# A change to a kernel

A Trainium2 kernel in raw Bass. Each change is traced through the code before it is run; then its result is given, and at the end why.

## The inputs

From the reference program:

~~~python
kernel_name = 'mk_macaron_d1_jaxref_r4_c60d41'
~~~

The reference program's inputs, by name, type and shape:

~~~text
L0_attn_x: float32 [16, 512, 256]
L0_attn_Wq: float32 [256, 256]
L0_attn_bq: float32 [256]
L0_attn_Wk: float32 [256, 256]
L0_attn_bk: float32 [256]
L0_attn_Wv: float32 [256, 256]
L0_attn_bv: float32 [256]
L0_attn_W0: float32 [256, 256]
L0_attn_b0: float32 [256]
L0_ffn_W_base: float32 [256, 256]
L0_ffn_b_base: float32 [256]
L0_ffn_W_enc: float32 [8, 256, 64]
L0_ffn_b_enc: float32 [8, 64]
L0_ffn_W_dec: float32 [8, 64, 256]
L0_ffn_b_dec: float32 [8, 256]
L0_ffn_W_down: float32 [8, 256, 64]
L0_ffn_b_down: float32 [8, 64]
L0_ffn_W_up: float32 [8, 64, 256]
L0_ffn_b_up: float32 [8, 256]
L0_ffn_connected_idx: int32 [8]
~~~

## The kernel

This version passes the check below. Parts that the changes do not touch are left out, as marked.

~~~python
from contextlib import ExitStack
import numpy as np
import concourse.bass as bass
from concourse import mybir
F32 = mybir.dt.float32
FR = mybir.dt.float32r
BF16 = mybir.dt.bfloat16
I32 = mybir.dt.int32
ALU = mybir.AluOpType
ACT = mybir.ActivationFunctionType
AX = mybir.AxisListType
B, S, D = 16, 512, 256
H, HD = 16, 16
N, R = 8, 64
T = S // 128
C = D // 128
G = H // 4
NP = N // 2
EPS = 1e-5
SCALE = 1.0 / 4.0
# ... lines 21 to 24 left out
CONST = dict(ident=128, half=N, less=N, cos=C * S, sin=C * S)
def constants():
    inv = (np.float32(1.0) / np.float32(10000.0) ** (np.arange(0, D, 2, dtype=np.float32) / np.float32(D)))
    ang = np.arange(S, dtype=np.float32)[:, None] * inv.astype(np.float32)[None, :]
    d = np.arange(D)
    cos = np.cos(ang)[:, d // 2].T.reshape(C, 128, S)
    sin = (np.sin(ang)[:, d // 2].T * np.where(d % 2, 1.0, -1.0)[:, None]).reshape(C, 128, S)
    n = np.arange(N)
    half = (np.arange(128)[:, None] // R == n[None, :] % 2)
    rows = [np.eye(128), half, np.tile(n - N, (128, 1)), *cos, *sin]
    return np.concatenate([r.astype(np.float32) for r in rows], axis=1)
class Batch:
    def __init__(self, number):
        self.number, self.odd, self.third = number, number % 2, number % 3
    def __add__(self, d):
        return Batch(self.number + d)
    def __sub__(self, d):
        return self + (-d)
def final(b):
    return b.number == B - 1
def initial(b):
    return b.number == 0
def at_most_last(b):
    return Batch(B - 1) if b.number > B - 1 else b
class Signal:
    def __init__(self, sem, per, unit=1):
        self.sem, self.per, self.unit = sem, per, unit
    def at(self, b, event):
        value = (b.number * self.per + event + 1) * self.unit
        return self.sem, max(value, 0)
STEPS = 16
LAG = 5
def schedule(do, number):
    i = Batch(number)
    n, p, pp = i + 1, i - 1, i - 2
    now, new, old, older, load = (0 <= x.number < B for x in (i, n, p, pp, i + 2))
    def step(name, *args):
        if name in do:
            do[name](*args)
    def attention(s, half):
        for b, m in ((i, s), (p, s + STEPS)):
            if not 0 <= b.number < B:
                continue
            if LAG <= m < LAG + STEPS: step("s2", b, m - LAG, half)
        if now:
            step("s1", i, s, half)
            if s % 4 == 3 and half: step("ms", i, s // 4)
# ... lines 72 to 78 stand in the diff
            step("tl", n, 0, 1)
            step("en", n, 0, 0)
        if t < 3: step("en", n, 0, t + 1)
        if t == 1:
            step("zs", n, 0)
            if initial(n): step("w1")
        if 3 <= t < 7: step("gr", n, 0, t - 3)
        if t == 7:
            step("cost", n, 0)
            step("pick", n, 0)
# ... lines 89 to 94 left out
        if t == 14:
            step("st", n, 2, 1)
            step("rs", n, 2)
    def queries(t):
# ... lines 99 to 104 left out
        if t == 18:
            step("tl", n, 2, 0)
            step("tl", n, 2, 1)
        if t == 19: step("qk", n, 0)
        if t == 20:
            step("ro1", n, 0)
            step("qk", n, 1)
        if t == 21:
            step("ro2", n, 0)
            step("ro1", n, 1)
            step("va", n, 0)
        if t == 22: step("va", n, 1)
        if t == 23:
            step("ro3", n, 0)
            step("ro2", n, 1)
            step("qk", n, 2)
        if t == 24:
            step("ro3", n, 1)
            step("ro1", n, 2)
            step("qk", n, 3)
        if t == 25: step("ro2", n, 2)
        if t == 26:
            step("lift", n, 0)
            step("lift", n, 1)
            step("ro1", n, 3)
        if t == 27:
            step("ro3", n, 2)
            step("ro2", n, 3)
        if t == 29: step("ro3", n, 3)
        if t == 30: step("b0", n)
    def second_ffn(t):
# ... lines 136 to 146 left out
        if t == 17:
            step("st", p, 1, 1)
            step("rs", p, 1)
# ... lines 150 to 152 left out
        if t == 20:
            step("tr", p, 1, 0)
            step("tl", p, 1, 0)
        if t == 21:
            step("tr", p, 1, 1)
            step("tl", p, 1, 1)
        if 23 <= t < 27: step("en", p, 1, t - 23)
        if t == 24: step("zs", p, 1)
        if 27 <= t < 31: step("gr", p, 1, t - 27)
        if t == 31:
            step("cost", p, 1)
            step("pick", p, 1)
# ... lines 165 to 170 left out
    def ahead(t):
        if t == 14: step("load", i + 2)
        if t == 23: step("st", i + 2, 0, 0)
        if t == 24:
            step("st", i + 2, 0, 1)
            step("rs", i + 2, 0)
# ... lines 177 to 182 left out
        if t == 30:
            step("tl", i + 2, 0, 0)
            step("tl", i + 2, 0, 1)
        if t == 31: step("en", i + 2, 0, 0)
    for t in range(2 * STEPS):
# ... lines 188 to 199 left out
def enter(do):
    first = Batch(0)
    for name, args in (("load", ()), ("st", (0, 0)), ("st", (0, 1)), ("rs", (0,)), ("lx", (0, 0)), ("lx", (0, 1)),
                       ("tr", (0, 0)), ("tr", (0, 1))):
        if name in do:
            do[name](first, *args)
def walk(do):
    for number in range(-1, B + 2):
        schedule(do, number)
def macaron(nc, x_in, Wq, bq, Wk, bk, Wv, bv, W0, b0, W_base, b_base, W_enc, b_enc, W_dec, b_dec, W_down, b_down,
            W_up, b_up, connected_idx, const, out):
    with ExitStack() as ctx:
        def sb(name, shape, dt=F32):
            return ctx.enter_context(nc.sbuf_tensor(name, shape, dt))
        def sem(name):
            return ctx.enter_context(nc.semaphore(name))
        def sig(name, per, unit=1):
            return Signal(sem(name), per, unit)
        w_0 = sb("w_0", [128, C, D])
        w_q, w_k, w_v = ([sb(f"{n}{x}", [128, C, D], FR) for x in "hl"] for n in ("w_q", "w_k", "w_v"))
        w_eh, w_el = (sb(n, [128, C, N, R], FR) for n in ("w_eh", "w_el"))
        w_bh, w_bl = (sb(n, [128, C, D], FR) for n in ("w_bh", "w_bl"))
        wd_all = sb("wd_all", [128, C, N, R])
        wu_all = sb("wu_all", [R + 1, N, D])
        w_dh, w_dl = (sb(n, [128, C, N * R], FR) for n in ("w_dh", "w_dl"))
        gram_w = sb("gram_w", [128, NP, 128])
        wb2 = sb("wb2", [128, NP])
        benc = sb("benc", [128, NP])
        bqk = sb("bqk", [128, 2, C])
        bd_t = sb("bd_t", [R, N])
        bd_sum = sb("bd_sum", [128, N])
# ... lines 231 to 237 stand in the diff
        for name, width in CONST.items():
            v[name] = cst[:, ofs:ofs + width]
            ofs += width
        ident = v["ident"]
# ... lines 242 to 250 stand in the diff
        h = sb("h", [128, NP, S])
        sx, sxx = ([sb(f"{n}{f}", [128, C]) for f in range(2)] for n in ("sx", "sxx"))
        r = [sb(f"r{f}", [128, NP]) for f in range(2)]
        z = [sb(f"z{f}", [128, N]) for f in range(2)]
        loss = [sb(f"loss{f}", [32, N]) for f in range(2)]
        tiny = [sb(f"tiny{f}", [32, 4]) for f in range(2)]
        key = [sb(f"key{f}", [128, 2, N]) for f in range(2)]
        adapter = [sb(f"adapter{f}", [32, 1], I32) for f in range(2)]
        zt = [sb(f"zt{f}", [128, C, N]) for f in range(2)]
        wdh, wdl = ([sb(f"{n}{f}", [128, C, R], FR) for f in range(2)] for n in ("wdh", "wdl"))
        wu_mT = [sb(f"wu_mT{f}", [128, D]) for f in range(2)]
        wu = [t[0:R + 1, :] for t in wu_mT]
        mT = wu_mT[0][96:128, 0:D // 2].bitcast(BF16).rearrange("p (k q) -> p k q", k=2)
        bdn = [sb(f"bdn{f}", [R, 1]) for f in range(2)]
        mid = [sb(f"mid{f}", [R + 1, S]) for f in range(2)]
        qb = [sb(f"qb{k}", [128, S]) for k in range(2)]
        qs = sb("qs", [128, 2, S])
        parts = [sb(f"parts{k}", [128, 3, S], BF16) for k in range(2)]
        stack = [sb(f"stack{a}", [KB + 2, H, S], BF16) for a in range(2)]
        va = [sb(f"va{o}", [128, T, H, 32]) for o in range(2)]
# ... lines 271 to 278 stand in the diff
        rz = sb("rz", [128, 2, H])
        on = xn[2]
        oT = sb("oT", [128, C, S])
        scratch = [[nc.dram_tensor(f"scratch{o}{k}", [8, HD, 3, S], BF16, kind="Internal").ap() for k in range(4)]
                   for o in range(2)]
# ... lines 284 to 289 stand in the diff
            return dense_bank(b, f, x if f else 1)
        def out_bank(x):
            return early[0] if x % 2 else late
        op_full = sig("op_full", 2)
        tr_full = [sig(f"tr_full{s}", C) for s in range(3)]
        en_full = [sig(f"en_full{f}", NP) for f in range(2)]
        gr_full = [sig(f"gr_full{f}", NP) for f in range(2)]
        cost_full = [sig(f"cost_full{f}", 1) for f in range(2)]
# ... lines 298 to 301 left out
        mt_full = sig("mt_full", G)
        nt_full = sig("nt_full", T)
        ot_full = sig("ot_full", C)
        x_loaded = sig("x_loaded", 1, 16)
        stored = sig("stored", 1, 16)
        st_done = [sig(f"st_done{s}", T) for s in range(3)]
        mv_done = [sig(f"mv_done{s}", T) for s in range(3)]
        rs_done = [sig(f"rs_done{s}", 1) for s in range(3)]
# ... lines 310 to 321 stand in the diff
        sel = [sig(f"sel{f}", 4) for f in range(2)]
        mid_done = [sig(f"mid_done{f}", 1) for f in range(2)]
        up_done = [sig(f"up_done{f}", 2) for f in range(2)]
        b0_done = sig("b0_done", 1)
        qb_done = sig("qb_done", 4)
# ... lines 327 to 337 left out
        s1_full = sig("s1_full", H * T)
        mx_done = sig("mx_done", H * T)
        mxh_done = sig("mxh_done", G)
        mxl_done = sig("mxl_done", G)
        mT_done = sig("mT_done", G)
# ... lines 343 to 349 stand in the diff
        oT_done = sig("oT_done", C)
        x2_done = sig("x2_done", 2)
        passed = sem("passed")
        s_ident = sem("s_ident")
        s_enc = sem("s_enc")
# ... lines 355 to 366 left out
        w_dec = raw[:, 0:2, :].rearrange("p a (b c) -> p (a b) c", c=D)
# ... lines 368 to 370 left out
        def _(sp):
            x_view = x_in.rearrange("b (t p) d -> b p t d", p=128)
            o_view = out.rearrange("b (t p) d -> b p t d", p=128)
            def load(b):
                sp.wait_ge(*up_done[0].at(b - 1, 1))
                sp.dma_start(xin[:], x_view[b.number]).then_inc(x_loaded.sem, 16)
            def bring(signal, dst, src):
                sp.dma_start(dst, src).then_inc(signal, 16)
            enter(dict(load=load))
            with nc.allow_non_contiguous_dma(reason="small bias columns, once"):
                tables = CONST["ident"] + CONST["half"] + CONST["less"]
# ... lines 382 to 398 left out
                bring(s_rest, b0_bc[:], b0.partition_broadcast(128))
# ... lines 400 to 402 left out
            def store(b):
                sp.wait_ge(*up_done[1].at(b, 1))
                sp.dma_start(o_view[b.number], x2[:]).then_inc(stored.sem, 16)
            def maxima(b, g):
                sp.wait_ge(*mT_done.at(b, g))
                for n in range(2):
                    sp.dma_start(stack[0][KB + n:KB + n + 1, 4 * g:4 * g + 4, :].rearrange("p a (t k) -> p (a t) k", k=128),
                                 mT[16 * n:16 * n + 16, g % 2, :]).then_inc(mq_done[g % 2].sem, 16)
            def put(b, k):
                sp.wait_ge(*lo_done.at(b, k))
                sp.dma_start(scratch[b.odd][k].rearrange("h d a n -> (h d) a n"), parts[k % 2][:]).then_inc(put_done[k].sem, 16)
            def lift(b, k):
                sp.wait_ge(*put_done[k].at(b, 0))
                sp.sem_inc(passed, 1)
                sp.wait_ge(*ex_done.at(b - 1, H * T * (k // 2 + 1) // 2 - 1))
                for j, part in enumerate((Q_PARTS, K_PARTS)[k % 2]):
                    sp.dma_start(stack[k % 2][HD * j:HD * j + HD, 8 * (k // 2):8 * (k // 2) + 8, :],
                                 scratch[b.odd][k][:, :, part, :].rearrange("h d n -> d h n")).then_inc(stacked[k].sem, 16)
            walk(dict(load=load, store=store, mt=maxima, ro3=put, lift=lift))
            sp.wait_ge(*stored.at(Batch(B - 1), 0))
        @block.tensor
        def _(pe):
# ... lines 425 to 432 left out
            def s2(b, n, half):
                g, t = divmod(n, T)
                if initial(b) and n == 0 and half == 0:
                    pe.wait_ge(s_rows, 16)
                if half == 0 and t == 0:
                    pe.wait_ge(*mq_done[g % 2].at(b, g // 2))
                for a in range(2 * half, 2 * half + 2):
# ... lines 440 to 455 stand in the diff
                if g == 0:
                    pe.wait_ge(*mid_done[1].at(b - 2, 0))
                elif g == 1:
                    pe.wait_ge(*x2_done.at(b - 1, 0))
                elif g == 2:
                    pe.wait_ge(*h_done[1].at(b - 1, 0))
# ... lines 462 to 469 stand in the diff
                if s == 0:
                    pe.wait_ge(*qb_done.at(b - 1, 2 + c))
                if s == 1 and not final(b):
                    pe.wait_ge(*(xT_done[1].at(b, c - 1) if c else mT_done.at(b + 1, 1)))
                if s == 2:
                    pe.wait_ge(*(up_done[0].at(b, 1) if c else x2_done.at(b - 2, 1)))
                for t in range(T):
                    last = pe.transpose(bank[:, 128 * t:128 * t + 128], xn[s][:, t, 128 * c:128 * c + 128], ident)
                last.then_inc(tr_full[s].sem, 1)
            def encode(b, f, p):
                bank = dense_bank(b, f, p)
                late_f = f and not final(b)
                if p == 0:
                    pe.wait_ge(*xl_done[f].at(b, C - 1))
                    pe.wait_ge(*xT_done[f].at(b, C - 1))
                elif late_f or p >= 2:
                    pe.wait_ge(*h_done[f].at(b, p - (1 if late_f else 2)))
                if f and p == 1 and not final(b):
                    pe.wait_ge(*mT_done.at(b + 1, 2))
                for c in range(C):
                    for w, x in ((w_eh, xh), (w_el, xh), (w_eh, xl)):
                        last = pe.matmul(bank, w[:, c, 2 * p:2 * p + 2, :].rearrange("p n r -> p (n r)"), x[f][:, c, :],
                                         start=(c == 0 and w is w_eh and x is xh), stop=(c == C - 1 and x is xl))
                last.then_inc(en_full[f].sem, 1)
            def gram(b, f, p):
                bank = dense_bank(b, f, p)
                late_f = f and not final(b)
# ... lines 497 to 500 left out
                elif late_f or p >= 2:
                    pe.wait_ge(*r_done[f].at(b, p - (1 if late_f else 2)))
                for c in range(C):
                    for w, x in ((w_dh, xh), (w_dl, xh), (w_dh, xl)):
                        pe.matmul(bank, w[:, c, 128 * p:128 * p + 128], x[f][:, c, :],
                                  start=(c == 0 and w is w_dh and x is xh), stop=False)
                pe.matmul(bank, gram_w[:, p, :], h[:, p, :], start=False, stop=True).then_inc(gr_full[f].sem, 1)
            def cost(b, f):
# ... lines 509 to 518 stand in the diff
                    pe.wait_ge(s_rest, 16 * REST_LOADS)
                    pe.wait_ge(s_fill, 5)
                pe.wait_ge(*sel[f].at(b, 3))
                if f and not final(b):
                    pe.wait_ge(*mT_done.at(b + 1, 3))
                for c in range(C):
                    for w, x in ((wdh, xh), (wdl, xh), (wdh, xl)):
                        last = pe.matmul(bank[0:R, :], w[f][:, c, :], x[f][:, c, :], start=(c == 0 and w is wdh and x is xh),
                                         stop=(c == C - 1 and x is xl))
                last.then_inc(dn_full[f].sem, 1)
            def up(b, f, half):
                bank = up_bank(b, f, half)
                if half == 0:
                    pe.wait_ge(*mid_done[f].at(b, 0))
                    if f and b.number + 2 < B:
                        pe.wait_ge(*mT_done.at(b + 2, 0))
                else:
                    pe.wait_ge(*up_done[f].at(b, 0))
                if initial(b) and f == 0:
                    pe.wait_ge(s_split, 2)
                for t in range(2 * half, 2 * half + 2):
                    o = bank[:, D * (t % 2):D * (t % 2) + D]
                    for c in range(C):
                        for n, (x, w) in enumerate(((xh, w_bh), (xh, w_bl), (xl, w_bh))):
                            pe.matmul(o, x[f][:, c, 128 * t:128 * t + 128], w[:, c, :], start=(c == 0 and n == 0), stop=False)
                    last = pe.matmul(o, mid[f][:, 128 * t:128 * t + 128], wu[f], start=False, stop=True)
                last.then_inc(up_full[f].sem, 1)
            def project(b, k):
                bank = early[k % 2]
                if k == 0:
                    if initial(b):
                        pe.wait_ge(s_split, 3)
                    pe.wait_ge(*xl_done[2].at(b, C - 1))
                elif k >= 2:
                    pe.wait_ge(*va_done.at(b, k - 2))
                w, m = (w_q, w_k)[k % 2], k // 2
                for c in range(C):
                    for n, (y, x) in enumerate(((w[0], xh[0]), (w[1], xh[0]), (w[0], xl[0]))):
                        last = pe.matmul(bank, y[:, c, 128 * m:128 * m + 128], x[:, c, :], start=(c == 0 and n == 0),
                                         stop=(c == C - 1 and n == 2))
                last.then_inc(qk_full.sem, 1)
            def values(b, half):
                bank = early[half]
                pe.wait_ge(*qb_done.at(b, half))
                for t in range(2 * half, 2 * half + 2):
                    for c in range(C):
                        for n, (x, y) in enumerate(((xh[0], w_v[0]), (xh[0], w_v[1]), (xl[0], w_v[0]))):
                            last = pe.matmul(bank[:, D * (t % 2):D * (t % 2) + D], x[:, c, 128 * t:128 * t + 128],
                                             y[:, c, :], start=(c == 0 and n == 0), stop=(c == C - 1 and n == 2))
                last.then_inc(va_full.sem, 1)
            def natural(b, t):
# ... lines 570 to 572 left out
                elif t == 0:
                    pe.wait_ge(*raw_done.at(b, G - 1))
                    pe.wait_ge(*(up_done[1].at(b - 1, 1)))
                    if not final(b):
                        pe.wait_ge(*mT_done.at(b + 1, 0))
                elif final(b):
                    pe.wait_ge(*x2_done.at(b - 1, 1))
                elif final(b + 1):
# ... lines 581 to 583 left out
                for g in range(G):
                    last = pe.transpose(bank[:, 128 * g:128 * g + 128], raw[:, g, 128 * t:128 * t + 128], ident)
                last.then_inc(nt_full.sem, 1)
            def out_transposed(b):
                pe.wait_ge(*on_done.at(b, T - 1))
                for c in range(C):
                    bank = out_bank(c)
                    for t in range(T):
                        last = pe.transpose(bank[:, 128 * t:128 * t + 128], on[:, t, 128 * c:128 * c + 128], ident)
                    last.then_inc(ot_full.sem, 1)
            def out_project(b, half):
                bank = out_bank(half)
                pe.wait_ge(*oT_done.at(b, C - 1))
                for t in range(2 * half, 2 * half + 2):
                    for c in range(C):
                        last = pe.matmul(bank[:, D * (t % 2):D * (t % 2) + D], oT[:, c, 128 * t:128 * t + 128],
                                         w_0[:, c, :], start=(c == 0), stop=(c == C - 1))
                last.then_inc(op_full.sem, 1)
            do = dict(s1=s1, s2=s2, pv=pv, mt=maxima, tr=transposed, en=encode, gr=gram, cost=cost, dn=down,
                          up=up, qk=project, va=values, nt=natural, ot=out_transposed, op=out_project)
            pe.wait_ge(s_ident, 16)
            pe.wait_ge(s_decoder, 16 * DECODER_LOADS)
            for p in range(NP):
                for c in range(C):
                    last = pe.transpose(ps[:, c, 128 * p:128 * p + 128], w_dec[:, p, 128 * c:128 * c + 128], ident)
            last.then_inc(s_wt, 1)
            enter(do)
            pe.wait_ge(s_dec, 1)
            for p in range(NP):
# ... lines 613 to 615 left out
                for c in range(C):
                    w = raw[:, 2 + c, 128 * p:128 * p + 128]
                    last = pe.matmul(ps[:, 3, 8 * p:8 * p + N], w, bdec[:, c, :], start=(c == 0), stop=(c == C - 1))
            last.then_inc(s_wt, 1)
            pe.wait_ge(s_split, 1)
            walk(do)
        @block.scalar
# ... lines 623 to 638 stand in the diff
                if initial(b) and g == 0:
# ... lines 640 to 646 stand in the diff
                        act.wait_ge(*shifting.at(b, 1))
                    for t in range(2 * half, 2 * half + 2):
                        act.activation(xn[1][:, t, 0:D], x2[:, t, :], ACT.Identity, bias=shift[:, t, :], scale=rs[1][:, t, :])\
                           .then_inc(xn_done[1].sem, 1)
            def transposed(b, s, c):
                if s < 2:
                    if c == 0:
                        act.wait_ge(*z_step[s].at(b - 1, 4))
                        act.wait_ge(*up_done[s].at(b - 1, 1))
                        act.wait_ge(*(xl_done[0].at(at_most_last(b + 2), C - 1) if s else xl_done[1].at(b - 3, C - 1)))
# ... lines 657 to 664 stand in the diff
            def encode(b, f, p):
                if p == 0:
                    act.wait_ge(*r_done[f].at(b - 1, NP - 1))
                act.wait_ge(*(r_done[0].at(at_most_last(b + 2), NP - 1) if f else r_done[1].at(b - 3, p)))
                bank = dense_bank(b, f, p)
                act.wait_ge(*en_full[f].at(b, p))
                act.activation(h[:, p, :], bank, ACT.Relu, bias=benc[:, p:p + 1]).then_inc(h_done[f].sem, 1)
            def down(b, f):
                bank = dense_bank(b, f, 1)
# ... lines 674 to 676 left out
            def project(b, k):
                bank = early[k % 2]
# ... lines 679 to 682 left out
                act.activation(qb[k % 2][:], bank, ACT.Identity, bias=bqk[:, k % 2, k // 2:k // 2 + 1])\
                   .then_inc(qb_done.sem, 1)
            def high(b, k):
                act.wait_ge(*(put_done[k - 2].at(b, 0) if k >= 2 else put_done[k + 2].at(b - 1, 0)))
                act.wait_ge(*rope_done.at(b, k))
                act.copy(parts[k % 2][:, 0, :], qb[k % 2][:]).then_inc(hi_done.sem, 1)
            def middle(b, k):
                act.wait_ge(*rest_done.at(b, k))
                act.copy(parts[k % 2][:, 1, :], qb[k % 2][:]).then_inc(mi_done.sem, 1)
            def out_transposed(b):
                act.wait_ge(*x2_done.at(b - 1, 1))
                for c in range(C):
                    act.wait_ge(*ot_full.at(b, c))
                    act.copy(oT[:, c, :], out_bank(c)).then_inc(oT_done.sem, 1)
            do = dict(s2=s2, pv=pv, mt=maxima, lx=normalise, tr=transposed, en=encode, dn=down, qk=project,
                           ro2=high, ro3=middle, ot=out_transposed)
# ... lines 699 to 704 left out
            act.copy(w_eh[:], w_e).then_inc(s_high, 1)
            enter(do)
            walk(do)
        @block.vector
        def _(dve):
            steps = [0]
            def link(ins):
                steps[0] += 1
                ins.then_inc(s_v, 1)
                dve.wait_ge(s_v, steps[0])
            def s1(b, hd, half):
                for t in range(2 * half, 2 * half + 2):
                    e = T * (hd % 4) + t
                    dve.wait_ge(*s1_full.at(b, T * hd + t))
                    dve.tensor_reduce(mx[:, hd // 4 % 2, e:e + 1], bank1[:, t % 2, :], AX.X, ALU.max).then_inc(mx_done.sem, 1)
# ... lines 720 to 728 stand in the diff
                dve.wait_ge(*(x_loaded.at(b, 0), x2_done.at(b, half), up_done[0].at(b, half))[s])
                for t in range(2 * half, 2 * half + 2):
                    dve.bn_stats(stats[s][:, t, :], src[:, t, :]).then_inc(st_done[s].sem, 1)
                for t in range(2 * half, 2 * half + 2):
                    dve.wait_ge(*st_done[s].at(b, t))
                    dve.sem_inc(passed, 1)
                    dve.bn_aggr(mv[s][:, t, :], stats[s][:, t, :]).then_inc(mv_done[s].sem, 1)
            def normalise(b, s, half):
                if s == 1:
                    return
                src = (xin, None, x1[b.third])[s]
# ... lines 740 to 745 stand in the diff
                                             in1=rs[s][:, t, :].to_broadcast([128, D]), op0=ALU.subtract, op1=ALU.mult)\
# ... lines 747 to 753 stand in the diff
                    dve.wait_ge(*xT_done[2].at(b, c))
# ... lines 755 to 762 stand in the diff
                                         accum_out=r[f][:, p:p + 1]).then_inc(r_done[f].sem, 1)
# ... lines 764 to 770 stand in the diff
                dve.tensor_copy(loss[f][:], bank[0:32, 0:N]).then_inc(loss_done[f].sem, 1)
            def choose(b, f):
                step, t, less = pick[f], tiny[f], v["less"][0:32]
                dve.wait_ge(*loss_done[f].at(b, 0))
                dve.tensor_reduce(t[:, 0:1], loss[f][:], AX.X, ALU.min).then_inc(step.sem, 1)
                dve.wait_ge(*step.at(b, 0))
                dve.scalar_tensor_tensor(out=key[f][0:32, 0, :], in0=loss[f][:], scalar=t[:, 0:1], in1=less,
                                         op0=ALU.is_equal, op1=ALU.mult).then_inc(step.sem, 1)
# ... lines 779 to 781 left out
                dve.scalar_tensor_tensor(out=key[f][0:32, 1, :], in0=less, scalar=t[:, 1:2], in1=cidx[0:32],
                                         op0=ALU.is_equal, op1=ALU.mult).then_inc(step.sem, 1)
                dve.wait_ge(*step.at(b, 3))
                dve.tensor_reduce(t[:, 2:3], key[f][0:32, 1, :], AX.X, ALU.add).then_inc(step.sem, 1)
                dve.wait_ge(*step.at(b, 4))
                dve.tensor_copy(adapter[f][:], t[:, 2:3]).then_inc(step.sem, 1)
            def up(b, f, half):
                bank = up_bank(b, f, half)
                dve.wait_ge(*up_full[f].at(b, half))
                src, dst = ((xin, x1[b.third]), (x2, x2))[f]
                q = slice(2 * half, 2 * half + 2)
                dve.scalar_tensor_tensor(out=dst[:, q, :], in0=bank.rearrange("p (t d) -> p t d", d=D), scalar=0.5,
# ... lines 794 to 800 stand in the diff
                                  bv_bc[:].rearrange("p (h d) -> p h d", d=HD).unsqueeze(1).to_broadcast([128, 2, H, HD]),
                                  ALU.add).then_inc(va_done.sem, 1)
            def swap(b, k):
                dve.wait_ge(*qb_done.at(b, k))
                dve.sem_inc(passed, 1)
                dve.stream_shuffle(qs[:, k % 2, :], qb[k % 2][:], [e ^ 1 for e in range(32)]).then_inc(sh_done.sem, 1)
                dve.wait_ge(*sh_done.at(b, k))
                dve.tensor_tensor(qs[:, k % 2, :], qs[:, k % 2, :], v["sin"][:, S * (k // 2):S * (k // 2) + S], ALU.mult).then_inc(sin_done.sem, 1)
            def low(b, k):
                dve.wait_ge(*mi_done.at(b, k))
                dve.tensor_tensor(parts[k % 2][:, 2, :], qb[k % 2][:], parts[k % 2][:, 1, :], ALU.subtract)\
                   .then_inc(lo_done.sem, 1)
# ... lines 813 to 820 stand in the diff
                dve.wait_ge(*rz_done.at(b, t))
                dve.tensor_tensor(on[:, t, :].rearrange("p (h d) -> p h d", d=HD), rows[:, :, 0:HD],
                                  rz[:, t % 2, :].unsqueeze(2).to_broadcast([128, H, HD]), ALU.mult).then_inc(on_done.sem, 1)
            def out_project(b, half):
                if half == 0:
                    dve.wait_ge(*stored.at(b - 1, 0))
                    dve.wait_ge(*b0_done.at(b, 0))
                bank = out_bank(half)
                dve.wait_ge(*op_full.at(b, half))
                q = slice(2 * half, 2 * half + 2)
# ... lines 831 to 837 stand in the diff
                sq = key[0]
                link(dve.tensor_tensor(sq[:], bdec[:], bdec[:], ALU.mult))
                link(dve.tensor_tensor(bd_sum[:], sq[:, 0, :], sq[:, 1, :], ALU.add))
                link(dve.tensor_scalar(bd_sum[:], bd_sum[:], S / 4.0, None, ALU.mult))
                link(dve.memset(gram_w[:], 0.0))
                dve.wait_ge(s_wt, 2)
                for p in range(NP):
                    for e in range(2):
                        q = slice(R * e, R * e + R)
                        dve.tensor_scalar(wb2[q, p:p + 1], ps[q, 3, 10 * p + e:10 * p + e + 1], -1.0, None, ALU.mult)
                        dve.tensor_copy(gram_w[q, p, R * e:R * e + R], ps[q, 2, 128 * p + R * e:128 * p + R * e + R])
                link(dve.tensor_copy(power[:], power[:]))
                dve.tensor_copy(power[:], power[:]).then_inc(s_ready, 1)
                link(dve.tensor_copy(z[0][:], cidx[:].bitcast(I32)))
                link(dve.tensor_scalar(z[1][:], z[0][:], 0.0, float(N), ALU.is_lt, ALU.mult))
                link(dve.tensor_tensor(z[0][:], z[0][:], z[1][:], ALU.add))
                link(dve.tensor_scalar(cidx[:], z[0][:], 0.0, float(N - 1), ALU.max, ALU.min))
                dve.wait_ge(s_rest, 16 * REST_LOADS)
                dve.tensor_tensor(wu_all[R:R + 1], wu_all[R:R + 1],
                                  x2[R:R + 1, 0:1, :].to_broadcast([1, N, D]), ALU.add).then_inc(s_ready, 1)
            def dense_weights():
                link(dve.tensor_copy(w_bh[:], w_b))
                dve.tensor_tensor(w_bl[:], w_b, w_bh[:].bitcast(F32), ALU.subtract).then_inc(s_split, 1)
                for raw_w, w in ((q_raw, w_q), (k_raw, w_k), (v_raw, w_v)):
                    link(dve.tensor_copy(w[0][:], raw_w))
                    last = dve.tensor_tensor(w[1][:], raw_w, w[0][:].bitcast(F32), ALU.subtract)
                    if w is not w_v:
                        link(last)
                last.then_inc(s_split, 1)
            do = dict(s1=s1, ms=split_maxima, st=statistics, lx=normalise, tl=low_part, gr=gram, cost=cost, pick=choose, up=up, va=values,
                           ro1=swap, ro3=low, nt=natural,
                           op=out_project, w1=decoder_weights, w2=dense_weights)
            dve.memset(power[:], -0.5).then_inc(s_const, 1)
            enter(do)
            dve.wait_ge(s_decoder, 16 * DECODER_LOADS)
            link(dve.tensor_scalar(bdec[:], bdec[:], -2.0, None, ALU.mult))
            dve.wait_ge(s_wt, 1)
            link(dve.tensor_copy(raw[:, 2, :], ps[:, 0, :]))
            dve.tensor_copy(raw[:, 3, :], ps[:, 1, :]).then_inc(s_dec, 1)
            dve.wait_ge(s_high, 1)
            dve.tensor_tensor(w_el[:], w_e, w_eh[:].bitcast(F32), ALU.subtract).then_inc(s_split, 1)
            walk(do)
        @block.gpsimd
        def _(pool):
            def deviations(b, s):
                pool.wait_ge(*mv_done[s].at(b, T - 1))
                pool.sem_inc(passed, 1)
                pool.tensor_scalar(rs[s][:], mv[s][:, :, 1:2], EPS, None, ALU.add).then_inc(eps_done[s].sem, 1)
                pool.wait_ge(*eps_done[s].at(b, 0))
                pool.tensor_tensor(rs[s][:], rs[s][:], power[:], ALU.pow).then_inc(rs_done[s].sem, 1)
                if s == 1:
                    pool.wait_ge(*rs_done[1].at(b, 0))
                    pool.tensor_tensor(shift[:], mv[1][:, :, 0:1], rs[1][:], ALU.mult).then_inc(shifting.sem, 1)
                    pool.wait_ge(*shifting.at(b, 0))
                    pool.sem_inc(passed, 1)
                    pool.tensor_scalar(shift[:], shift[:], -1.0, None, ALU.mult).then_inc(shifting.sem, 1)
            def bias_x1(b):
                pool.wait_ge(*xn_done[2].at(b, T - 1))
                x = x1[b.third]
                pool.tensor_tensor(x[:], x[:], b0_bc[:].unsqueeze(1).to_broadcast([128, T, D]), ALU.add)\
                    .then_inc(b0_done.sem, 1)
            def low_part(b, s, c):
# ... lines 900 to 906 stand in the diff
                q = qb[k % 2]
                pool.wait_ge(*sh_done.at(b, k))
                pool.tensor_tensor(q[:], q[:], v["cos"][:, S * (k // 2):S * (k // 2) + S], ALU.mult).then_inc(cos_done.sem, 1)
                pool.wait_ge(*cos_done.at(b, k))
                pool.wait_ge(*sin_done.at(b, k))
                pool.tensor_tensor(q[:], q[:], qs[:, k % 2, :], ALU.add).then_inc(rope_done.sem, 1)
            def rest(b, k):
                q = qb[k % 2]
                pool.wait_ge(*hi_done.at(b, k))
                pool.tensor_tensor(q[:], q[:], parts[k % 2][:, 0, :], ALU.subtract).then_inc(rest_done.sem, 1)
            def offsets(b, f):
                zs = z_step[f]
                pool.wait_ge(*loss_done[f].at(b - 1, 0))
                pool.wait_ge(*xT_done[f].at(b, C - 1))
                for c in range(C):
                    pool.sem_inc(passed, 1)
                    pool.tensor_scalar(zt[f][:, c, :], bdec[:, c, :], sx[f][:, c:c + 1], None, ALU.mult).then_inc(zs.sem, 1)
                pool.wait_ge(*zs.at(b, 1))
                pool.tensor_tensor(zt[f][:, 0, :], zt[f][:, 0, :], zt[f][:, 1, :], ALU.add).then_inc(zs.sem, 1)
                pool.wait_ge(*zs.at(b, 2))
                pool.tensor_tensor(zt[f][:, 0, :], zt[f][:, 0, :], bd_sum[:], ALU.add).then_inc(zs.sem, 1)
                pool.wait_ge(*zs.at(b, 3))
                pool.sem_inc(passed, 1)
                pool.tensor_scalar(zt[f][:, 0, :], zt[f][:, 0, :], sxx[f][:, 0:1], sxx[f][:, 1:2], ALU.add, ALU.add)\
                    .then_inc(zs.sem, 1)
            def choose(b, f):
                if initial(b):
                    pool.wait_ge(s_ready, 2)
                pool.wait_ge(*pick[f].at(b, 5))
                pool.wait_ge(*up_done[f].at(b - 1, 1))
                pool.sem_inc(passed, 1)
                n = pool.value_load(adapter[f][0:1, 0:1], min_val=0, max_val=N - 1)
                w = wd_all[:, :, bass.ds(n, 1), :].rearrange("p c o r -> p c (o r)")
                pool.tensor_copy(wdh[f][:], w).then_inc(sel[f].sem, 1)
                pool.tensor_copy(bdn[f][:], bd_t[:, bass.ds(n, 1)]).then_inc(sel[f].sem, 1)
                pool.wait_ge(*sel[f].at(b, 0))
                pool.sem_inc(passed, 1)
                pool.tensor_tensor(wdl[f][:], w, wdh[f][:].bitcast(F32), ALU.subtract).then_inc(sel[f].sem, 1)
                pool.tensor_copy(wu[f], wu_all[:, bass.ds(n, 1), :].rearrange("p o d -> p (o d)")).then_inc(sel[f].sem, 1)
            do = dict(rs=deviations, tl=low_part, b0=bias_x1, ro1=rotate, ro2=rest, zs=offsets, pick=choose)
            pool.memset(minus, -1.0).then_inc(s_fill, 1)
            pool.wait_ge(s_fill, 1)
            for f in range(2):
                pool.memset(mid[f][R:R + 1, :], 1.0).then_inc(s_fill, 1)
                pool.wait_ge(s_fill, f + 2)
            for o in range(2):
                pool.memset(va[o][:, :, :, HD:2 * HD], 1.0).then_inc(s_fill, 1)
                if o == 0:
                    pool.wait_ge(s_fill, 4)
            pool.wait_ge(s_const, 1)
            enter(do)
            pool.wait_ge(s_ready, 1)
            walk(do)
# ... lines 960 to 962 left out
def kernel(**inputs):
# ... lines 964 to 967 left out
    for name, a in [(n, inputs[n]) for n in _INS] + [("const", constants())]:
        a = np.ascontiguousarray(a)
        arrays[f"in_{name}_dram"] = a
        args.append(nc.dram_tensor(f"in_{name}_dram", a.shape, mybir.dt.from_np(a.dtype), kind="ExternalInput").ap())
    args.append(nc.dram_tensor("out_0_dram", (B, S, D), F32, kind="ExternalOutput").ap())
# ... lines 973 to 975 left out
~~~

## The check

Each version is built for the chip and then run in the instruction-level simulator with its race detector on. The run must end, and the outputs must be finite and agree with the reference within bounds. A version can fail by a data race, a semaphore race, a deadlock, NaN or inf, wrong values, a read of memory that it has not written, or a refusal by the build. The simulator fills memory that was never written with NaN and refuses most reads of bytes that still belong to an earlier tile.

## Change 1, to the kernel above

~~~diff
--- before.py
+++ after.py
@@ -72,7 +72,7 @@
         for b, m in ((i, s), (p, s + STEPS)):
             if not 0 <= b.number < B:
                 continue
-            if LAG < m <= LAG + STEPS and half == (m < LAG + STEPS): step("pv", b, m - LAG - 1)
+            if LAG < m <= LAG + STEPS and (m - LAG) % 2 == 0 and half == (m < LAG + STEPS): step("pv", b, (m - LAG) // 2 - 1)
     def first_ffn(t):
         if initial(n) and t == 0:
             step("tl", n, 0, 0)
@@ -231,7 +231,6 @@
         bdec = sb("bdec", [128, C, N])
         bv_bc, b0_bc = sb("bv_bc", [128, D]), sb("b0_bc", [128, D])
         cst = sb("cst", [128, sum(CONST.values())])
-        ident_b = sb("ident_b", [128, 128], BF16)
         cidx = sb("cidx", [128, N])
         power = sb("power", [128, T, 1])
         ofs, v = 0, {}
@@ -242,9 +241,9 @@
         xin = sb("xin", [128, T, D])
         x1 = [sb(f"x1_{o}", [128, T, D]) for o in range(3)]
         x2 = sb("x2", [128, T, D])
-        xn = [sb(f"xn{s}", [128, T, D]) for s in range(3)]
+        xn = [sb(f"xn{s}", [128, T, D]) for s in range(2)]
+        xn.append(xn[0])
         whole = sb("whole", [128, C, S])
-        squares = sb("squares", [128, 2, C, S], BF16)
         xh, xl = ([sb(f"{n}{f}", [128, C, S], FR) for f in range(2)] for n in ("xh", "xl"))
         stats, mv, rs = ([sb(f"{n}{s}", [128, T, w]) for s in range(3)] for n, w in (("st", 6), ("mv", 2), ("rs", 1)))
         shift = sb("shift", [128, T, 1])
@@ -271,8 +270,10 @@
         minus = mT[0:2].rearrange("p k q -> p (k q)")
         ones = va[0][:, 0, 0, HD:HD + 1].to_broadcast([128, 32])
         mx = sb("mx", [128, 2, 4 * T])
-        mx2 = sb("mx2", [128, 2, 2, 4 * T], BF16)
-        pr = sb("pr", [128, 2, 4, S])
+        mx_id = sb("mx_id", [128, 128 + 64], BF16)
+        ident_b = mx_id[:, 32:160]
+        mx2 = [mx_id[:, 160 * o:160 * o + 32].rearrange("p (a b) -> p a b", a=2) for o in range(2)]
+        pr = sb("pr", [128, 3, 4, S])
         w_e = pr[:, 0, 0:2, :].rearrange("p c (n r) -> p c n r", r=R)
         w_b, q_raw, k_raw, v_raw = (pr[:, x // 4, x % 4, :].rearrange("p (c d) -> p c d", d=D) for x in range(2, 6))
         raw = sb("raw", [128, G, S])
@@ -284,6 +285,8 @@
         ps = ctx.enter_context(nc.psum_tensor("ps", [128, 8, 512], F32))
         bank1, bank2, bank_o = ps[:, 0:2, :], ps[:, 2:4, :], ps[:, 4, :]
         late, early = ps[:, 5, :], [ps[:, 6, :], ps[:, 7, :]]
+        def held(b, n):
+            return pr[:, (b.number * G * T + n) % 3]
         def dense_bank(b, f, x):
             return late if f == 1 and not final(b) else early[x % 2]
         def up_bank(b, f, x):
@@ -310,12 +313,12 @@
         eps_done = [sig(f"eps_done{s}", 1) for s in range(3)]
         shifting = sig("shifting", 2)
         xn_done = [sig(f"xn_done{s}", T) for s in range(3)]
-        xh_done = [sig(f"xh_done{s}", C) for s in range(2)]
         xl_done = [sig(f"xl_done{s}", C) for s in range(3)]
         xT_done = [sig(f"xT_done{s}", C) for s in range(3)]
         h_done = [sig(f"h_done{f}", NP) for f in range(2)]
         r_done = [sig(f"r_done{f}", NP) for f in range(2)]
         z_step = [sig(f"z_step{f}", 5) for f in range(2)]
+        zr_done = [sig(f"zr_done{f}", 1) for f in range(2)]
         zm_done = [sig(f"zm_done{f}", 1) for f in range(2)]
         loss_done = [sig(f"loss_done{f}", 1) for f in range(2)]
         pick = [sig(f"pick{f}", 6) for f in range(2)]
@@ -343,7 +346,7 @@
         mq_done = [sig(f"mq_done{k}", G // 2, 32) for k in range(2)]
         s2_full = sig("s2_full", H * T)
         ex_done = sig("ex_done", H * T)
-        pv_done = sig("pv_done", G * T)
+        pv_done = sig("pv_done", G * T // 2)
         raw_done = sig("raw_done", G)
         rz_done = sig("rz_done", T)
         on_done = sig("on_done", T)
@@ -440,16 +443,18 @@
                     pe.wait_ge(*ex_done.at(b, 4 * n + a - 2))
                     pe.matmul(bank2[:, a % 2, :], stack[1][:, 4 * g + a, 128 * t:128 * t + 128],
                               stack[0][:, 4 * g + a, :], start=True, stop=True).then_inc(s2_full.sem, 1)
-            def pv(b, n):
-                g, t = divmod(n, T)
-                if n == 0:
+            def pv(b, m):
+                g = 2 * m // T
+                if m == 0:
                     pe.wait_ge(*va_done.at(b, 1))
-                if t == 0:
+                if 2 * m % T == 0:
                     pe.wait_ge(*raw_done.at(b, g - 1))
-                pe.wait_ge(*ex_done.at(b, 4 * n + 3))
-                for a in range(4):
-                    last = pe.matmul(bank_o[32 * a:32 * a + 32, :], va[b.odd][:, t, 4 * g + a, :], pr[:, n % 2, a, :],
-                                     start=(t == 0), stop=(t == T - 1))
+                pe.wait_ge(*ex_done.at(b, 8 * m + 7))
+                for n in (2 * m, 2 * m + 1):
+                    t = n % T
+                    for a in range(4):
+                        last = pe.matmul(bank_o[32 * a:32 * a + 32, :], va[b.odd][:, t, 4 * g + a, :], held(b, n)[:, a, :],
+                                         start=(t == 0), stop=(t == T - 1))
                 last.then_inc(pv_done.sem, 1)
             def maxima(b, g):
                 bank = late
@@ -462,8 +467,7 @@
                 else:
                     pe.wait_ge(*loss_done[1].at(b - 1, 0))
                 pe.wait_ge(*mxl_done.at(b, g))
-                pe.transpose(bank[0:32, 0:64].bitcast(BF16), mx2[:, g % 2, :, :].rearrange("p a b -> p (a b)"),
-                             ident_b[:]).then_inc(mt_full.sem, 1)
+                pe.transpose(bank[:, 0:64].bitcast(BF16), mx_id[:, 64 * (g % 2):64 * (g % 2) + 128], ident_b).then_inc(mt_full.sem, 1)
             def transposed(b, s, c):
                 bank = dense_bank(b, s, c)
                 pe.wait_ge(*xn_done[s].at(b, T - 1))
@@ -509,10 +513,8 @@
                 bank = dense_bank(b, f, 0)
                 if initial(b):
                     pe.wait_ge(s_fill, 5)
-                pe.wait_ge(*z_step[f].at(b, 4))
                 pe.wait_ge(*zm_done[f].at(b, 0))
-                pe.matmul(bank[0:32, 0:N], ones, zt[f][:, 0, :], start=True, stop=False)
-                pe.matmul(bank[0:32, 0:N], ones, z[f][:], start=False, stop=True).then_inc(cost_full[f].sem, 1)
+                pe.matmul(bank[0:32, 0:N], ones, z[f][:], start=True, stop=True).then_inc(cost_full[f].sem, 1)
             def down(b, f):
                 bank = dense_bank(b, f, 1)
                 if initial(b):
@@ -623,16 +625,16 @@
         def _(act):
             def s2(b, n, half):
                 if half == 0:
-                    act.wait_ge(*pv_done.at(b, n - 2))
+                    act.wait_ge(*pv_done.at(b, (n - 3) // 2))
                 for a in range(2 * half, 2 * half + 2):
                     act.wait_ge(*s2_full.at(b, 4 * n + a))
-                    act.activation(pr[:, n % 2, a, :], bank2[:, a % 2, :], ACT.Exp, scale=SCALE).then_inc(ex_done.sem, 1)
-            def pv(b, n):
-                g, t = divmod(n, T)
-                if t == T - 1:
+                    act.activation(held(b, n)[:, a, :], bank2[:, a % 2, :], ACT.Exp, scale=SCALE).then_inc(ex_done.sem, 1)
+            def pv(b, m):
+                g = 2 * m // T
+                if m % 2 == 1:
                     if g == 0:
                         act.wait_ge(*on_done.at(b - 1, T - 1))
-                    act.wait_ge(*pv_done.at(b, n))
+                    act.wait_ge(*pv_done.at(b, m))
                     act.copy(raw[:, g, :], bank_o).then_inc(raw_done.sem, 1)
             def maxima(b, g):
                 bank = late
@@ -640,7 +642,7 @@
                     act.wait_ge(s_rows, 16)
                 act.wait_ge(*mt_full.at(b, g))
                 act.wait_ge(*mq_done[g % 2].at(b, g // 2 - 1))
-                act.copy(mT[:, g % 2, :], bank[0:32, 0:64].bitcast(BF16)).then_inc(mT_done.sem, 1)
+                act.copy(mT[:, g % 2, :], bank[96 * (g % 2):96 * (g % 2) + 32, 0:64].bitcast(BF16)).then_inc(mT_done.sem, 1)
             def normalise(b, s, half):
                 if s == 1:
                     if half == 0:
@@ -657,8 +659,8 @@
                     bank = dense_bank(b, s, c)
                     act.wait_ge(*tr_full[s].at(b, c))
                     act.activation(whole[:, c, :], bank, ACT.Identity, accum_out=sx[s][:, c:c + 1])
-                    act.copy(xh[s][:, c, :], bank).then_inc(xh_done[s].sem, 1)
-                    act.activation(squares[:, s, c, :], bank, ACT.Square, accum_out=sxx[s][:, c:c + 1]).then_inc(xT_done[s].sem, 1)
+                    act.copy(xh[s][:, c, :], bank)
+                    act.activation(xl[s][:, c, :], bank, ACT.Square, accum_out=sxx[s][:, c:c + 1]).then_inc(xT_done[s].sem, 1)
                 else:
                     act.wait_ge(*tr_full[s].at(b, c))
                     act.copy(xh[0][:, c, :], early[c]).then_inc(xT_done[s].sem, 1)
@@ -720,9 +722,9 @@
             def split_maxima(b, g):
                 dve.wait_ge(*mT_done.at(b, g - 2))
                 dve.wait_ge(*mx_done.at(b, 4 * T * (g + 1) - 1))
-                dve.tensor_copy(mx2[:, g % 2, 0, :], mx[:, g % 2, :]).then_inc(mxh_done.sem, 1)
+                dve.tensor_copy(mx2[g % 2][:, 0, :], mx[:, g % 2, :]).then_inc(mxh_done.sem, 1)
                 dve.wait_ge(*mxh_done.at(b, g))
-                dve.tensor_tensor(mx2[:, g % 2, 1, :], mx[:, g % 2, :], mx2[:, g % 2, 0, :], ALU.subtract)\
+                dve.tensor_tensor(mx2[g % 2][:, 1, :], mx[:, g % 2, :], mx2[g % 2][:, 0, :], ALU.subtract)\
                    .then_inc(mxl_done.sem, 1)
             def statistics(b, s, half):
                 src = (xin, x2, x1[b.third])[s]
@@ -740,6 +742,8 @@
                 if half == 0:
                     if s == 2:
                         dve.wait_ge(*ot_full.at(b - 2, C - 1))
+                    else:
+                        dve.wait_ge(*tr_full[2].at(b - 1, C - 1))
                     dve.wait_ge(*rs_done[s].at(b, 0))
                 for t in range(2 * half, 2 * half + 2):
                     dve.scalar_tensor_tensor(out=xn[s][:, t, 0:D], in0=src[:, t, :], scalar=mv[s][:, t, 0:1],
@@ -747,7 +751,7 @@
                         .then_inc(xn_done[s].sem, 1)
             def low_part(b, s, c):
                 if s == 0:
-                    dve.wait_ge(*xh_done[0].at(b, c))
+                    dve.wait_ge(*xT_done[0].at(b, c))
                     dve.tensor_tensor(xl[0][:, c, :], whole[:, c, :], xh[0][:, c, :].bitcast(F32), ALU.subtract)\
                         .then_inc(xl_done[0].sem, 1)
                 elif s == 2:
@@ -755,8 +759,6 @@
                     dve.tensor_tensor(xl[0][:, c, :], early[c], xh[0][:, c, :].bitcast(F32), ALU.subtract)\
                         .then_inc(xl_done[2].sem, 1)
             def gram(b, f, p):
-                if p == 0:
-                    dve.wait_ge(*zm_done[f].at(b - 1, 0))
                 bank = dense_bank(b, f, p)
                 dve.wait_ge(*gr_full[f].at(b, p))
                 dve.scalar_tensor_tensor(out=bank, in0=bank, scalar=wb2[:, p:p + 1], in1=h[:, p, :], op0=ALU.add, op1=ALU.mult,
@@ -764,7 +766,11 @@
                 if p == NP - 1:
                     dve.wait_ge(*r_done[f].at(b, NP - 1))
                     dve.tensor_tensor(z[f][:].rearrange("p (a e) -> p a e", e=2), r[f][:].unsqueeze(2).to_broadcast([128, NP, 2]),
-                                      v["half"].rearrange("p (a e) -> p a e", e=2), ALU.mult).then_inc(zm_done[f].sem, 1)
+                                      v["half"].rearrange("p (a e) -> p a e", e=2), ALU.mult).then_inc(zr_done[f].sem, 1)
+                    dve.wait_ge(*z_step[f].at(b, 4))
+                    dve.sem_inc(passed, 1)
+                    dve.wait_ge(*zr_done[f].at(b, 0))
+                    dve.tensor_tensor(z[f][:], z[f][:], zt[f][:, 0, :], ALU.add).then_inc(zm_done[f].sem, 1)
             def cost(b, f):
                 bank = dense_bank(b, f, 0)
                 dve.wait_ge(*cost_full[f].at(b, 0))
@@ -794,7 +800,7 @@
                                          in1=src[:, q, :], op0=ALU.mult, op1=ALU.add).then_inc(up_done[f].sem, 1)
             def values(b, half):
                 if half == 0:
-                    dve.wait_ge(*pv_done.at(b - 2, G * T - 1))
+                    dve.wait_ge(*pv_done.at(b - 2, G * T // 2 - 1))
                 bank = early[half]
                 dve.wait_ge(*va_full.at(b, half))
                 dve.tensor_tensor(va[b.odd][:, 2 * half:2 * half + 2, :, 0:HD], bank.rearrange("p (t h d) -> p t h d", t=2, d=HD),
@@ -813,8 +819,7 @@
             def natural(b, t):
                 if t == 0:
                     dve.wait_ge(*oT_done.at(b - 1, C - 1))
-                    if not final(b):
-                        dve.wait_ge(*tr_full[2].at(b + 1, C - 1))
+                    dve.wait_ge(*tr_full[0].at(at_most_last(b + 2), C - 1))
                 dve.wait_ge(*nt_full.at(b, t))
                 rows = out_bank(t).rearrange("p (h e) -> p h e", e=32)
                 dve.reciprocal(rz[:, t % 2, :], rows[:, :, HD]).then_inc(rz_done.sem, 1)
@@ -831,7 +836,7 @@
                 dve.tensor_tensor(x2[:, q, :], bank.rearrange("p (t d) -> p t d", d=D), x1[b.third][:, q, :], ALU.add)\
                    .then_inc(x2_done.sem, 1)
             def decoder_weights():
-                link(dve.tensor_copy(ident_b[:], ident))
+                link(dve.tensor_copy(ident_b, ident))
                 link(dve.tensor_scalar(w_dh[:], w_decT, -2.0, None, ALU.mult))
                 link(dve.scalar_tensor_tensor(out=w_dl[:], in0=w_decT, scalar=-2.0, in1=w_dh[:].bitcast(F32), op0=ALU.mult,
                                               op1=ALU.subtract))
@@ -900,7 +905,7 @@
                 if s == 1:
                     if c == 0:
                         pool.wait_ge(*up_done[1].at(b - 1, 1))
-                    pool.wait_ge(*xh_done[1].at(b, c))
+                    pool.wait_ge(*xT_done[1].at(b, c))
                     pool.tensor_tensor(xl[1][:, c, :], whole[:, c, :], xh[1][:, c, :].bitcast(F32), ALU.subtract)\
                         .then_inc(xl_done[1].sem, 1)
             def rotate(b, k):
~~~

### Trace

**Step 1. The diff in order.**
- `attention`: pv stepped on alternate m, with a pair index.
- `ident_b`, `mx2` tiles removed; both become views of `mx_id` [128,192] BF16.
- `xn[2]` becomes `xn[0]`, so `on` is also `xn[0]`. `squares` removed.
- `pr` grows from two to three slots, picked by `held(b, n)`.
- Semaphores: `xh_done` out, `zr_done` in, `pv_done` per batch 16 to 8.
- PE `pv` does two n per call. PE `maxima` transposes 128 columns into `late`.
- `cost` becomes one matmul on `z`.
- ACT: s2 wait `(n - 3) // 2`, pv copy at odd m, mT read at partition 0 or 96, squares into `xl[s]`.
- DVE: split writes `mx2[g % 2]`, normalise(0) waits `tr_full[2]`, low_part waits `xT_done`, gram adds zt into z, values and natural get new waits.
- Pool: low_part waits `xT_done[1]`.

**Step 2. Space and semaphores.** Removed per partition: squares 2·2·512·2 = 4096, one xn 4·256·4 = 4096, ident_b 256, mx2 128, total 8576 bytes. Added: one pr slot 4·512·4 = 8192 and mx_id 384, total 8576. The net is zero. Two semaphores go and two come.

**Step 3. Does pv run for every pair, once?** The condition takes m = 7, 9, ..., 21, giving index 0 to 7. For m < 21 it runs at half 1, and m = 21 at half 0. Eight calls match `pv_done` per batch `G * T // 2`. Pair 0 covers n = 0, 1 with t = 0, 1; pair 1 covers t = 2, 3, g = 0; pair 7 gives g = 3. `start=(t == 0)` falls in even pairs and `stop` in odd ones. `ex_done.at(b, 8 * m + 7)` is 4(2m+1)+3, the last exp of n = 2m+1. ACT copies at m odd after `pv_done.at(b, m)`, four times, and PE waits `raw_done(b, g-1)` when 2m % 4 == 0.

**Step 4. Can an exp overwrite a live slot?** The slot is (16b+n) % 3, so its former occupant is global n−3.
- n = 3: (0)//2 = 0, pair 0 holds n = 0. n = 4: pair 0 holds n = 1. n = 5: pair 1 holds n = 2.
- n = 15: pair 6 holds n = 12.
- b = 1, n = 0: −3//2 = −2, value 8−2+1 = 7, so pair 6 of batch 0, which holds 13; 16−3 = 13.
- b = 1, n = 1 and 2: −1, value 8, pair 7, holding 14 and 15.

The wait stands at half 0 and covers all four heads. Every reuse is guarded exactly.

**Step 5. Can those waits lock?** s2(3) is issued at m = 8 and pair 0 at m = 7. s2(5) is at m = 10, pair 1 at m = 9. Across batches, s2(i,0) at s = 5 needs pair 6 of p, issued at s = 3; s2(i,1) at s = 6 needs pair 7, issued at s = 5 half 0. PE places s2(i,0,0) before pair 7, but that s2 waits for ex_done of p through 63, which rests on pair 6 at most. No cycle.

**Step 6. Start-up contents of pr.** `w_e`, `w_b` and the raw weights lie in slots 0 and 1. The first exp follows projections that wait `s_split` 3, after DVE read them. Slot 2 is read only after exps n = 2 write it.

**Step 7. The maxima transpose.** For g even the columns are 0:128, mx2[0] at 0:32 followed by identity, so the maxima land on partitions 0:32. For g odd the columns are 64:192; mx2[1] at 160:192 becomes offset 96:128, and ACT reads `96 * (g % 2)`. DVE writing 160:192 touches neither 0:128 nor identity 32:160, and writing 0:32 touches neither 64:192 nor identity. Reuse of the same half waits `mT_done.at(b, g - 2)`. `ident_b` is written in `decoder_weights` at the first trip, earlier on DVE than any `mxl_done`. The output is 2-byte, unit step, even length, which the Trainium skill's PSUM page gives as landing in place.

**Step 8. `late` is now written on all 128 partitions: does an old guard cover only 0:32?** g = 0 waits `mid_done[1](b-2)`; in the upper half the gram products are already behind `zm_done`, which PE awaited in cost, and the g = 3 transpose of b−1 with ACT's read of it is behind `mq_done[1]`, which PE awaited in s2. g = 1 waits x2_done, g = 2 h_done, both full height. g = 3 waits `loss_done[1]`, a DVE event after its gram accesses. Later users (tr 1, encode, down, natural, up) wait `mT_done`. Guarded.

**Step 9. One buffer for xn[0], xn[2] and on.** Iteration i orders: on(i−1), xn[2](i+1), xn[0](i+2).
- xn[2](i+1) waits `ot_full.at(b - 2)` = i−1.
- xn[0](i+2) waits `tr_full[2].at(b - 1)` = i+1; b = 0 gives value 0, b = 1 needs batch 0 from earlier in the same trip.
- on(i) next trip waits `tr_full[0]` of i+2.
- xn[2](n) against PE reading xn[0](n): DVE low_part(n,0) already waited `xT_done[0]`, which follows tr_full[0].

Is the tail open? on(14) waits only tr_full[0](15), not tr_full[2](15). DVE low_part(15, 2) waited `xT_done[2].at(b, c)` in trip 14, and ACT gave that after `tr_full[2]`. on(15) sits behind the same wait. Pool's bias waits xn_done and reads x1, not xn. This holds.

**Step 10. Squares into xl[s].** Do earlier readers of xl finish first? ACT waits `tr_full[s].at(b, c)`; PE issued that transpose after the last matmuls reading xl[0] (qk 3, t = 24) or xl[1] (f = 1 of the previous batch). The TensorE page states that matmuls complete in program order. The prior DVE or Pool write was awaited by PE through xl_done. low_part then overwrites after `xT_done`, whose increment sits on the Square itself, and ScalarE is FIFO, so whole and xh precede it. The output dtype FR is the one the ACT copy to xh already uses; accum_out stays fp32. For s = 2 no square is made. The left-out setup lines may name xl, which cannot be told, but no changed line depends on it.

**Step 11. z plus zt.** The old two matmuls summed ones·zt and ones·z; one matmul on z+zt gives the same total. DVE waits `z_step.at(b, 4)`, the fifth of five increments, and `zr_done` before the in-place add. The dropped `zm_done(b-1)` wait guarded r[f] against its reader; DVE now waited `zr_done` of b−1 itself. z is rewritten after DVE cost waited `cost_full(b-1)`. Pool rewrites zt after `loss_done(b-1)`, later than the DVE read. PE cost waits zm_done, after r_done 3.

**Step 12. Does DVE waiting for Pool lock?** zs is at t = 1 and 24, gram p = 3 at t = 6 and 30. Pool's queue before zs needs DVE work only from t ≤ 24 (or, at start, w1 at t = 1). No cycle. The values wait `pv_done(b-2, 7)` matches the new count.

**Step 13. Weighing.** No fault was found. The riskiest access is the shared xn[0] rewritten as `on`; it is closed by `dve.wait_ge(*tr_full[0].at(at_most_last(b + 2), C - 1))` together with the low_part wait on `xT_done[2]`. The remaining doubt is in left-out lines that might use a changed count. The forecast is that the version passes.

Verdict before the run: it passes the check (chance of passing: 88 in 100).

### Result

The version passed the check.

## Why change 1 passed

A near version failed with a data race:

~~~text
RaceCondition: Single-core race (core 0)
READ(ps) without proper synchronization with prior op WRITE(ps) which is Activation instruction #6, but this READ is only synchronized with Activation instructions through #0.
Prior Instruction I-12024 : ACT Activation wait:S[tr_full0]>=1 out=[dt.float32@ps_set+3072:[[4096, 128], [1, 512]], dt.float32@sx0_set:[[2, 128], [1, 1]]] in=[dt.float32@ps_set+3072:[[4096, 128], [1, 512]], 0, 1, 0] func=ActivationFunctionType.Identity 
Current Instruction I-12025 : ACT TensorCopy out=[dt.float32r@xh0_set:[[1024, 128], [1, 512]]] in=[dt.float32@ps_set+3072:[[4096, 128], [1, 512]]] 
~~~

From that version to this one (the hunks that bear on the fault; 4 others are left out):

~~~diff
--- before.py
+++ after.py
@@ -242,5 +242,7 @@
         x1 = [sb(f"x1_{o}", [128, T, D]) for o in range(3)]
         x2 = sb("x2", [128, T, D])
-        xn = [sb(f"xn{s}", [128, T, D]) for s in range(3)]
+        xn = [sb(f"xn{s}", [128, T, D]) for s in range(2)]
+        xn.append(xn[0])
+        whole = sb("whole", [128, C, S])
         xh, xl = ([sb(f"{n}{f}", [128, C, S], FR) for f in range(2)] for n in ("xh", "xl"))
         stats, mv, rs = ([sb(f"{n}{s}", [128, T, w]) for s in range(3)] for n, w in (("st", 6), ("mv", 2), ("rs", 1)))
@@ -654,7 +656,8 @@
                         act.wait_ge(*z_step[s].at(b - 1, 4))
                         act.wait_ge(*up_done[s].at(b - 1, 1))
+                        act.wait_ge(*(xl_done[0].at(at_most_last(b + 2), C - 1) if s else xl_done[1].at(b - 3, C - 1)))
                     bank = dense_bank(b, s, c)
                     act.wait_ge(*tr_full[s].at(b, c))
-                    act.activation(bank, bank, ACT.Identity, accum_out=sx[s][:, c:c + 1])
+                    act.activation(whole[:, c, :], bank, ACT.Identity, accum_out=sx[s][:, c:c + 1])
                     act.copy(xh[s][:, c, :], bank)
                     act.activation(xl[s][:, c, :], bank, ACT.Square, accum_out=sxx[s][:, c:c + 1]).then_inc(xT_done[s].sem, 1)
@@ -746,8 +751,12 @@
                         .then_inc(xn_done[s].sem, 1)
             def low_part(b, s, c):
-                f = s % 2
-                dve.wait_ge(*xT_done[s].at(b, c))
-                dve.tensor_tensor(xl[f][:, c, :], dense_bank(b, f, c), xh[f][:, c, :].bitcast(F32), ALU.subtract)\
-                    .then_inc(xl_done[s].sem, 1)
+                if s == 0:
+                    dve.wait_ge(*xT_done[0].at(b, c))
+                    dve.tensor_tensor(xl[0][:, c, :], whole[:, c, :], xh[0][:, c, :].bitcast(F32), ALU.subtract)\
+                        .then_inc(xl_done[0].sem, 1)
+                elif s == 2:
+                    dve.wait_ge(*xT_done[2].at(b, c))
+                    dve.tensor_tensor(xl[0][:, c, :], early[c], xh[0][:, c, :].bitcast(F32), ALU.subtract)\
+                        .then_inc(xl_done[2].sem, 1)
             def gram(b, f, p):
                 bank = dense_bank(b, f, p)
@@ -894,4 +902,11 @@
                 pool.tensor_tensor(x[:], x[:], b0_bc[:].unsqueeze(1).to_broadcast([128, T, D]), ALU.add)\
                     .then_inc(b0_done.sem, 1)
+            def low_part(b, s, c):
+                if s == 1:
+                    if c == 0:
+                        pool.wait_ge(*up_done[1].at(b - 1, 1))
+                    pool.wait_ge(*xT_done[1].at(b, c))
+                    pool.tensor_tensor(xl[1][:, c, :], whole[:, c, :], xh[1][:, c, :].bitcast(F32), ALU.subtract)\
+                        .then_inc(xl_done[1].sem, 1)
             def rotate(b, k):
                 q = qb[k % 2]
~~~

The most exposed place is the ACT chain in `transposed`, now `act.activation(whole[:, c, :], bank, ACT.Identity, ...)`, `act.copy(xh[s][:, c, :], bank)` and the Square into `xl[s]`, with one increment on the last. All three only read `bank`, none reads another's output, and no two of them write the same buffer, so no wait between them is needed. DVE and Pool read `whole` and `xh` and rewrite `xl` after `xT_done`, which the Square raises last on a FIFO engine.

The near version shows what the separate destination prevents. It wrote `act.activation(bank, bank, ACT.Identity, ...)` and then copied `bank` to `xh[s]`. The message names that pair: the Activation writing `ps`, then an ACT TensorCopy reading it, synchronised only "through #0". That this same-engine read after write needs synchronization comes from the message; the Trainium skill on VectorE gives stale reads measured on trn2 for same-engine reads without a semaphore. In this version the low parts of s = 0 and s = 1 read `whole`, and that of s = 2 reads `early[c]`, which ACT only copies from, so nothing needs a rewritten bank.

The other risks close as well: three `pr` slots by `pv_done.at(b, (n - 3) // 2)`, and the shared `xn[0]` by `ot_full.at(b - 2, C - 1)`, `tr_full[2].at(b - 1, C - 1)` and `tr_full[0].at(at_most_last(b + 2), C - 1)`, together with DVE's waits on `xT_done` in low_part and on `oT_done` in natural.

The trace in hindsight. The forecast was right. Steps 4, 9 and 10 decided it. Recounted: 8576 bytes leave and 8576 arrive; pairs 0 to 7 run at m = 7, 9, ..., 21; batch 1, n = 0 waits for value 7, which is pair 6 of batch 0, holding slots' n = 12 and 13; `z_step` has five increments. Step 10 used the FIFO order for completion only, but did not ask whether one ACT operation reads what the one before it wrote, the near version's fault; this version has no such read. Step 9 leans on the place of `nt`, `lx` and `tr` in left-out schedule lines, and step 13 left a doubt about unseen uses of changed counts; the pass settles both for the simulator. Chip behaviour: not run.

To carry over. When a change drops the semaphores inside a chain on one engine, check at least that no operation in the chain reads what an earlier one wrote, and that every outside reader waits for the last increment.
